# A change to a kernel

A Trainium2 kernel in Tile. Each change is traced through the code before it is run; then its result is given, and at the end why.

## The inputs

The reference program's inputs, by name, type and shape:

~~~text
x: float32 [2, 128, 256]
ctx_1024: float32 [2, 2048, 128]
mask_BxS2_bf1: bool [2, 2048]
L0_xattn_Wq: float32 [256, 2048]
L0_xattn_Wk: float32 [128, 1024]
L0_xattn_Wv: float32 [128, 1024]
L0_xattn_Wo: float32 [2048, 256]
L0_attn_W_in: float32 [256, 512]
L0_attn_conv_w: float32 [256, 256, 4]
L0_attn_conv_b: float32 [256]
L0_attn_W_x: float32 [256, 160]
L0_attn_W_dt: float32 [128, 256]
L0_attn_b_dt: float32 [256]
L0_attn_A_log: float32 [256, 16]
L0_attn_D: float32 [256]
L0_attn_W_out: float32 [256, 256]
L0_ffn_w1: float32 [1024, 256]
L0_ffn_w2: float32 [256, 1024]
L1_xattn_Wq: float32 [256, 256]
L1_xattn_bq: float32 [256]
L1_xattn_Wk: float32 [128, 256]
L1_xattn_bk: float32 [256]
L1_xattn_Wv: float32 [128, 256]
L1_xattn_bv: float32 [256]
L1_xattn_Wkv_dca: float32 [128, 512]
L1_xattn_bkv_dca: float32 [512]
L1_xattn_qn_w: float32 [16]
L1_xattn_qn_b: float32 [16]
L1_xattn_kn_w: float32 [16]
L1_xattn_kn_b: float32 [16]
L1_xattn_kn_dca_w: float32 [16]
L1_xattn_kn_dca_b: float32 [16]
L1_xattn_Wo: float32 [256, 256]
L1_xattn_bo: float32 [256]
L1_attn_qkv: float32 [256, 768]
L1_attn_o_proj: float32 [256, 256]
L1_attn_gamma: float32 [256]
L1_attn_beta: float32 [256]
L1_ffn_gate_W_packed: int32 [2048, 128]
L1_ffn_gate_scales: float32 [2048, 8]
L1_ffn_up_W_packed: int32 [2048, 128]
L1_ffn_up_scales: float32 [2048, 8]
L1_ffn_down_W_packed: int32 [256, 1024]
L1_ffn_down_scales: float32 [256, 64]
L2_xattn_Wq: float32 [256, 2048]
L2_xattn_Wk: float32 [128, 1024]
L2_xattn_Wv: float32 [128, 1024]
L2_xattn_Wo: float32 [2048, 256]
L2_attn_q_w: float32 [256, 256]
L2_attn_q_b: float32 [256]
L2_attn_k_w: float32 [256, 256]
L2_attn_k_b: float32 [256]
L2_attn_v_w: float32 [256, 256]
L2_attn_v_b: float32 [256]
L2_attn_o_w: float32 [256, 256]
L2_attn_o_b: float32 [256]
L2_attn_q_norm_gamma: float32 [16]
L2_attn_q_norm_beta: float32 [16]
L2_attn_k_norm_gamma: float32 [16]
L2_attn_k_norm_beta: float32 [16]
L2_ffn_norm_w: float32 [256]
L2_ffn_router_w: float32 [32, 256]
L2_ffn_w1: float32 [32, 256, 256]
L2_ffn_w2: float32 [32, 128, 256]
L2_ffn_sg: float32 [256, 256]
L2_ffn_su: float32 [256, 256]
L2_ffn_sd: float32 [256, 256]
L3_xattn_Wq: float32 [256, 2048]
L3_xattn_Wk: float32 [128, 1024]
L3_xattn_Wv: float32 [128, 1024]
L3_xattn_Wo: float32 [2048, 256]
L3_attn_in_proj_w: float32 [1288, 256]
L3_attn_out_proj_w: float32 [256, 512]
L3_attn_D: float32 [8]
L3_attn_dt_bias: float32 [8]
L3_attn_A_log: float32 [8]
L3_attn_bnorm_w: float32 [128]
L3_attn_cnorm_w: float32 [128]
L3_attn_ln_w: float32 [256]
L3_attn_ln_b: float32 [256]
L3_ffn_gate_w: float32 [8, 256]
L3_ffn_w13: float32 [8, 512, 256]
L3_ffn_w2: float32 [8, 256, 256]
L3_ffn_sw1: float32 [256, 256]
L3_ffn_sw2: float32 [256, 256]
L3_ffn_sw3: float32 [256, 256]
L3_ffn_expert_bias: float32 [8]
~~~

## The kernel

This version passes the check below. Parts that the changes do not touch are left out, as marked.

~~~python
import math
from contextlib import ExitStack
import numpy as np
import concourse.bass as bass
import concourse.tile as tile
from concourse import mybir
from concourse.masks import make_identity
F32 = mybir.dt.float32
F16 = mybir.dt.float16
BF16 = mybir.dt.bfloat16
I32 = mybir.dt.int32
U8 = mybir.dt.uint8
FP8 = mybir.dt.float8e4
AF = mybir.ActivationFunctionType
ALU = mybir.AluOpType
AX = mybir.AxisListType
P = 128
B = 2
T = 128
D = 256
S = 2048
NCH = 16
NEG = -1e30
RND = 1.5 * 2.0**23
SIZE = {F32: 4, I32: 4, mybir.dt.uint32: 4, F16: 2, BF16: 2, U8: 1}
XSLOTS = ((64, 8), (1024, 3))
SLOTS = ((64, 56), (512, 10), (1024, 11), (2048, 10), (4096, 13))
NE, NP, NT = 5, 2, 6
LAG, FREE = 4, 15
HI = (1, 1)
OS = 1
EXC = 0
HPX, HPB, HPS = 0, 0, 0
XS, XV, BG = 2, 2, 3
MXW = "xattn2"
PACE = {}
def bc(ap, axis, n):
    ap = ap.unsqueeze(axis)
    shape = list(ap.shape)
    shape[axis] = n
    return ap.to_broadcast(shape)
class Net:
    def __init__(self, tc, ctx, I):
        self.tc, self.nc, self.I = tc, tc.nc, I
        nc = self.nc
        self.c = ctx.enter_context(tc.tile_pool(name="cst", bufs=1))
        self.s = ctx.enter_context(tc.tile_pool(name="wrk", bufs=1))
        self.pp = ctx.enter_context(tc.tile_pool(name="psm", bufs=1, space=bass.MemoryType.PSUM))
        self.dr = ctx.enter_context(tc.tile_pool(name="drm", bufs=1, space=bass.MemoryType.DRAM))
        self.n = 0
        self.cx, self.kv, self.streams, self.done, self.busy = {}, {}, {}, set(), False
        self.idf = self.const("idf", [P, P], F32)
        make_identity(nc, self.idf)
        self.idb = self.const("idb", [P, P], BF16)
        nc.vector.tensor_copy(self.idb, self.idf)
        self.idh = self.const("idh", [P, P], F16)
        nc.vector.tensor_copy(self.idh, self.idf)
        self.ident = {F32: self.idf, BF16: self.idb, F16: self.idh}
        self.ones = self.const("ones", [P, P], F32)
        nc.gpsimd.memset(self.ones, 1.0)
        self.b14 = self.const("b14", [P, 1], F32)
        nc.gpsimd.memset(self.b14, 10.0 * math.log(2.0))
        self.oneb = self.const("oneb", [P, P], BF16)
        nc.gpsimd.memset(self.oneb, 1.0)
        self.iota = self.const("iota", [P, 32], F32)
        nc.gpsimd.iota(self.iota, [[1, 32]], base=0, channel_multiplier=0, allow_small_or_imprecise_dtypes=True)
        self.bmask = self.const("bmask", [P, 8], F32)
        nc.gpsimd.memset(self.bmask, 1.0)
        nc.gpsimd.affine_select(out=self.bmask, in_=self.bmask, compare_op=ALU.is_ge, fill=0.0, base=0,
                                pattern=[[-16, 8]], channel_multiplier=1)
        nc.gpsimd.affine_select(out=self.bmask, in_=self.bmask, compare_op=ALU.is_ge, fill=0.0, base=15,
                                pattern=[[16, 8]], channel_multiplier=-1)
        self.up = self.const("up", [P, P], F32)
        self.low = self.const("low", [P, P], F32)
        self.cmask = self.const("cmask", [P, P], F32)
        for m, base, step, cm, on, off in ((self.up, 0, 1, -1, 1.0, 0.0), (self.low, -1, -1, 1, 1.0, 0.0),
                                           (self.cmask, 0, -1, 1, 0.0, NEG)):
            nc.gpsimd.memset(m, on)
            nc.gpsimd.affine_select(out=m, in_=m, compare_op=ALU.is_ge, fill=off, base=base, pattern=[[step, P]],
                                    channel_multiplier=cm)
        self.fold = self.const("fold", [P, 64], F32)
        nc.vector.tensor_tensor(self.fold, self.idf[:, :64], self.idf[:, 64:], ALU.add)
    def name(self, s):
        self.n += 1
        return f"{s}_{self.n}"
    def const(self, tag, shape, dt):
        return self.c.tile(shape, dt, tag=tag, name=tag)
    def t(self, tag, shape, dt=F32, bufs=1):
        n = SIZE[dt]
        for k in shape[1:]:
            n *= k
        if self.th[3]:
            size, num = next((s, k) for s, k in XSLOTS if n <= s)
            return self.s.tile([P] + list(shape[1:]), dt, tag=f"x{size}", name=self.name(tag), bufs=num)[: shape[0]]
        size, num = next((s, k) for s, k in SLOTS if n <= s)
        return self.s.tile([P] + list(shape[1:]), dt, tag=f"s{size}", name=self.name(tag), bufs=num)[: shape[0]]
    def x_tile(self, b):
        return self.c.tile([P, D], F32, tag=f"x{b}", name=self.name("x"), bufs=2)
    def ps(self, shape=(P, 512), dt=F32):
        tag, k = (("xs", XS), ("bg", BG))[self.th[2]]
        return self.pp.tile(list(shape), dt, tag=tag, name=self.name(tag), bufs=k)
    def acc(self, shape):
        tag, k = (("xv", XV), ("bav", 1))[self.th[2]]
        return self.pp.tile(list(shape), F32, tag=tag, name=self.name(tag), bufs=k)
    def mm(self, out, lhsT, rhs, start, stop):
        self.nc.tensor.matmul(out, lhsT, rhs, start=start, stop=stop)
    def mm3(self, out, lh, ll, rh, rl, start, stop):
        self.mm(out, lh, rh, start, False)
        self.mm(out, lh, rl, False, False)
        self.mm(out, ll, rh, False, stop)
    def tr(self, out, in_):
        n = in_.shape[0]
        self.nc.tensor.transpose(out, in_, self.ident[in_.dtype][:n, :n])
    def split(self, src, hi, lo, scale=None, hi_eng="act", lo_eng="dve"):
        nc = self.nc
        if hi_eng == "act":
            if scale is None:
                nc.scalar.copy(hi, src)
            else:
                nc.scalar.mul(hi, src, scale)
        elif scale is None:
            nc.vector.tensor_copy(hi, src)
        else:
            nc.vector.tensor_scalar(hi, src, scale, None, ALU.mult)
        if scale is not None:
            nc.vector.scalar_tensor_tensor(lo, src, scale, hi, ALU.mult, ALU.subtract)
        elif lo_eng == "pool":
            nc.gpsimd.tensor_tensor(lo, src, hi, ALU.subtract)
        else:
            nc.vector.tensor_tensor(lo, src, hi, ALU.subtract)
    def load(self, tag, name, shape, dt=F32, bufs=1, src=None):
        t = self.t(tag, shape, dt, bufs)
        self.nc.sync.dma_start(t, self.I[name] if src is None else src)
        return t
    def rstd(self, out, var, eps, scale=1.0, tag="rs"):
        nc = self.nc
        n, p = var.shape[-1], var.shape[0]
        h = self.t(f"{tag}h{n}", [P, n], bufs=2)[:p]
        t = self.t(f"{tag}t{n}", [P, n], bufs=2)[:p]
        r = self.t(f"{tag}r{n}", [P, n], bufs=2)[:p]
        nc.vector.tensor_scalar(h, var, 0.5 * scale, 0.5 * eps, ALU.mult, ALU.add)
        ti, ri = t.bitcast(I32), r.bitcast(I32)
        nc.vector.tensor_scalar(ti, h.bitcast(I32), 1, None, ALU.arith_shift_right)
        nc.vector.tensor_scalar(ri, ti, -1.0, float(0x5F3759DF - (1 << 22) - (1 << 31)), ALU.mult, ALU.add)
        for k in range(3):
            if n == 1:
                nc.vector.scalar_tensor_tensor(t, r, h, r, ALU.mult, ALU.mult)
            else:
                nc.vector.tensor_tensor(t, r, r, ALU.mult)
                nc.vector.tensor_tensor(t, t, h, ALU.mult)
            nc.vector.scalar_tensor_tensor(out if k == 2 else r, t, 1.5, r, ALU.subtract, ALU.mult)
    def ln(self, out, x, b, eps=1e-5):
        nc = self.nc
        st = self.t("lnst", [P, 6])
        mv = self.t("lnmv", [P, 2])
        r = self.t("lnr", [P, 1])
        nc.vector.bn_stats(st, x)
        nc.vector.bn_aggr(mv, st)
        self.rstd(r, mv[:, 1:2], eps)
        nc.vector.tensor_scalar(out, x, mv[:, 0:1], r, ALU.subtract, ALU.mult)
    def xnorm(self, x, b):
        xn = self.t("xn", [P, D], bufs=2)
        self.ln(xn, x, b)
        return xn
    def transT(self, src, b, n=2):
        ps = self.ps([P, n, T])
        for k in range(n):
            self.tr(ps[:, k], src[:, k * P : (k + 1) * P])
        return ps
    def xT32(self, xn, b):
        ps = self.transT(xn, b)
        o = self.t("xT", [P, 2, T], bufs=2)
        self.nc.scalar.copy(o, ps)
        return o
    def xT16(self, xn, b):
        ps = self.transT(xn, b)
        h = self.t("xTh", [P, 2, T], F16, bufs=2)
        l = self.t("xTl", [P, 2, T], F16, bufs=2)
        self.split(ps, h, l)
        return h, l
    def prep_ctx(self, b):
        nc = self.nc
        idx = self.t("idx", [P, NCH])
        nc.gpsimd.iota(idx, [[1, NCH]], base=0, channel_multiplier=NCH, allow_small_or_imprecise_dtypes=True)
        I = self.I
        m8 = self.load("m8", "", [P, NCH], U8, src=I["maskN"][b])
        cn = [self.load("cn", "", [P, 8, P], src=I["ctxN"][b][:, 8 * k : 8 * k + 8]) for k in range(2)]
        hs = [slice(1024 * k, 1024 * k + 1024) for k in range(2)]
        mr = [self.load("mr", "", [P, 1024], U8, src=I["maskR"][b : b + 1, h].to_broadcast([P, 1024])) for h in hs]
        cT = [self.load("cT", "", [P, 1024], src=I["ctxT"][b][:, h]) for h in hs]
        mf = self.t("mf", [P, NCH])
# ... lines 192 to 195 left out
        mn = self.t("mn", [P, 1])
        nc.vector.tensor_reduce(mn, key, AX.X, ALU.min)
        ps = self.ps()
        self.tr(ps[:1, :P], mn)
        m1 = self.t("m1", [1, 1])
        nc.vector.tensor_reduce(m1, ps[:1, :P], AX.X, ALU.min)
        self.mm(ps[:, 256:257], self.ones[:1, :], m1, True, True)
        oh = self.t("oh", [P, NCH])
# ... lines 204 to 213 left out
        for k in range(2):
            cs = self.t("cs", [P, 1024])
            nc.vector.tensor_copy(cs, row.to_broadcast([P, 1024]))
            nc.vector.copy_predicated(cs, mr[k], cT[k])
            self.split(cs, h[:, hs[k]], l[:, hs[k]], lo_eng="pool")
        yield 8
        for k in range(2):
            js = slice(8 * k, 8 * k + 8)
            nc.vector.tensor_tensor(cn[k], cn[k], bc(mf[:, js], 2, P), ALU.mult)
            self.split(cn[k], ah[:, js, :P], al[:, js], lo_eng="pool")
        nc.vector.tensor_copy(ah[:, :, P], mf)
# ... lines 225 to 227 left out
    def wait(self, key):
        while key not in self.done:
            yield 1
    def xattn(self, b, x, L):
        nc = self.nc
        cTh, cTl, cah, cal = self.cx[b]
        I = self.I
# ... lines 235 to 238 left out
        xt = lambda tag, sh, dt=F32, k=1: self.s.tile(sh, dt, tag=tag, name=self.name(tag), bufs=k)
        ya = xt("xya", [P, D], F32, 2)
        def wload(g):
            s = st[g]
            s["wq"] = xt("xwq", [P, 2, D], F32, 2)
            nc.sync.dma_start(s["wq"], I[f"{L}_Wq"][:, :, g * D : (g + 1) * D])
            s["wk"] = xt("xwk", [P, P], F32, 2)
            nc.sync.dma_start(s["wk"], I[f"{L}_WkT"][:, g])
        def wload2(g):
            s = st[g]
            s["wv"] = xt("xwv", [P, P], F32, 2)
            nc.sync.dma_start(s["wv"], I[f"{L}_Wv"][:, g])
            s["wo"] = xt("xwo", [P, 2, D], F32, 2)
            nc.sync.dma_start(s["wo"], I[f"{L}_Wo"][:, 2 * g : 2 * g + 2])
        def qproj(g):
            s = st[g]
            wq = s.pop("wq")
            xg = self.pp.tile([P, 2 * T], F32, tag="xv", name=self.name("xv"), bufs=XV)
            for i in range(2):
                for c in range(2):
                    self.mm(xg[:, i * T : (i + 1) * T], wq[:, c, i * P : (i + 1) * P], xT[:, c], c == 0, c == 1)
            s["q32"] = xt("xq", [P, 2 * T], F32, 2)
            nc.scalar.copy(s["q32"], xg)
        def qk(g):
            s = st[g]
            xg = self.pp.tile([P, 2 * T], F32, tag="xv", name=self.name("xv"), bufs=XV)
            self.mm(xg, s.pop("wk"), s.pop("q32"), True, True)
            qh = xt("xqh", [P, 2 * T], F16, 2)
            ql = xt("xql", [P, 2 * T], F16, 2)
            self.split(xg, qh, ql)
            s["q"] = qh, ql
        def scores(h, k):
            qh, ql = (z[:, (h % 2) * T : (h % 2 + 1) * T] for z in st[h // 2]["q"])
            if k == 0:
                hd[h]["mx"] = xt("xmx", [P, 4], F32, 3)
            S_ = hd[h]["S", k] = xt("xE", [P, 1024], F32, NE)
            for a in range(2):
                pt = self.ps()
                r = slice(1024 * k + 512 * a, 1024 * k + 512 * a + 512)
                self.mm3(pt, qh, ql, cTh[:, r], cTl[:, r], True, True)
                nc.vector.tensor_scalar(S_[:, 512 * a : 512 * a + 512], pt, 1.0, -3e38, ALU.mult, ALU.max,
                                        accum_out=hd[h]["mx"][:, 2 * k + a : 2 * k + a + 1])
        def expo(h, k):
            if k == 0:
                m = xt("xm", [P, 2], F32, 3)
                nc.vector.tensor_reduce(m[:, :1], hd[h]["mx"], AX.X, ALU.max)
                nc.vector.tensor_scalar(m[:, 1:], m[:, :1], -sc, 10.0 * math.log(2.0), ALU.mult, ALU.add)
                hd[h]["m"] = m
            ex = hd[h].pop(("S", k))
            nc.scalar.activation(ex, ex, AF.Exp, bias=hd[h]["m"][:, 1:], scale=sc)
            hl = xt("xP", [P, 2, 1024], F16, NP)
            self.split(ex, hl[:, 0], hl[:, 1], hi_eng="act" if HI[k] else "dve", lo_eng="pool")
            pT = hd[h][k] = xt("xPT", [P, 16, T], F16, NT)
            nc.sync.dma_start(pT, hl.rearrange("p a s -> p (a s)"), transpose=True)
        def av(h, k):
            pT = hd[h].pop(k)
            if k == 0:
                hd[h]["pa"] = self.pp.tile([P, P + 1], F32, tag="xv", name=self.name("xv"), bufs=XV)
            pa = hd[h]["pa"]
            for j in range(8):
                c = 8 * k + j
                self.mm(pa, pT[:, j], cah[:, c], c == 0, False)
                self.mm(pa[:, :P], pT[:, j], cal[:, c], False, False)
                self.mm(pa, pT[:, 8 + j], cah[:, c], False, c == NCH - 1)
            if k == 0:
                return
            rs = xt("xrs", [P, 1], F32, 2)
            nc.vector.tensor_scalar(rs, pa[:, P:], 1e-30, None, ALU.max)
            nc.vector.reciprocal(rs, rs)
            if h % 2 == 0:
                st[h // 2]["o"] = xt("xo", [P, 2, P], F32, 2)
            nc.scalar.mul(st[h // 2]["o"][:, h % 2], pa[:, :P], rs)
        def otr(g):
            o = st[g].pop("o")
            xg = self.pp.tile([P, 2 * T], F32, tag="xv", name=self.name("xv"), bufs=XV)
            for i in range(2):
                self.tr(xg[:, i * T : (i + 1) * T], o[:, i])
            st[g]["oc"] = xt("xoc", [P, 2 * T], F32, 1)
            nc.scalar.copy(st[g]["oc"], xg)
        def vproj(g):
            xg = self.pp.tile([P, 2 * T], F32, tag="xv", name=self.name("xv"), bufs=XV)
            self.mm(xg, st[g].pop("wv"), st[g].pop("oc"), True, True)
            st[g]["OT"] = xt("xOT", [P, 2 * T], F32, 1)
            nc.scalar.copy(st[g]["OT"], xg)
        def oproj(g):
            OT, wo = st[g].pop("OT"), st[g].pop("wo")
            xg = self.pp.tile([P, D], F32, tag="xv", name=self.name("xv"), bufs=XV)
            for i in range(2):
                self.mm(xg, OT[:, i * T : (i + 1) * T], wo[:, i], i == 0, i == 1)
            out = self.x_tile(b) if g == 7 else ya
            nc.vector.tensor_tensor(out, xg, ya if g else x, ALU.add)
            return out
        ok = lambda h: 0 <= h < 16
# ... lines 332 to 336 left out
        for h in range(16 + LAG + 4):
            e = h - LAG
            if h % 2 == 0 and ok(h):
                if ok(h + 4):
                    wload(h // 2 + 2)
# ... lines 342 to 344 left out
            if ok(h - 1):
                expo(h - 1, 0)
            if ok(h) and ok(h + 2 - h % 2):
                (qk if h % 2 else qproj)(h // 2 + 1)
            if ok(e):
                av(e, 0)
            yield 3.3
            if e % 2 == 0 and ok(e - 2):
                otr(e // 2 - 1)
            if e % 2 and ok(e - 3):
                vproj((e - 3) // 2)
            if e % 2 == 0 and ok(e - 4):
                xo = oproj(e // 2 - 2)
            if ok(h):
                scores(h, 1)
            if ok(h - 1):
                expo(h - 1, 1)
            if ok(e):
                av(e, 1)
            if h == FREE:
                self.busy = False
                self.done.add("first")
            yield 3.3
        yield 2
        return xo
    def softplus(self, out, z, tag):
        nc = self.nc
        sh = list(z.shape)
        e, s, s2, p = (self.t(f"{tag}{k}", sh) for k in range(4))
        nc.vector.scalar_tensor_tensor(e, z, -1.0, z, ALU.mult, ALU.max)
        nc.scalar.activation(e, e, AF.Exp, scale=-1.0)
        nc.vector.tensor_scalar(s, e, 2.0, None, ALU.add)
        nc.vector.reciprocal(s, s)
        nc.vector.tensor_tensor(s, s, e, ALU.mult)
        nc.vector.tensor_tensor(s2, s, s, ALU.mult)
        nc.vector.tensor_scalar(p, s2, 1.0 / 13, None, ALU.mult)
        for k in (11, 9, 7, 5, 3):
            nc.vector.scalar_tensor_tensor(p, p, 1.0 / k, s2, ALU.add, ALU.mult)
        nc.vector.scalar_tensor_tensor(p, p, 1.0, s, ALU.add, ALU.mult)
        nc.vector.tensor_scalar(e, z, 0.0, None, ALU.max)
        nc.vector.scalar_tensor_tensor(out, p, 2.0, e, ALU.mult, ALU.add)
    def mamba(self, b, x):
        nc = self.nc
        t = lambda tag, sh, dt=F32: self.t(f"ma_{tag}", sh, dt)
        I = self.I
        vec = self.load("ma_vec", "L0a_vec", [P, 2, 19])
        Win = self.load("ma_Win", "L0a_Win", [P, 2, 512])
        conv = [self.load("ma_conv", "", [P, 4, D], src=I["L0a_conv"][:, c]) for c in range(2)]
        Wx = self.load("ma_Wx", "L0a_Wx", [P, 2, 192])
        Wdt = self.load("ma_Wdt", "L0a_Wdt", [P, D])
        Wout = self.load("ma_Wout", "L0a_Wout", [P, 2, D])
        cb, bdt, Dv = vec[:, :, 0], vec[:, :, 1], vec[:, :, 2]
        A = t("A", [P, 2, 16])
        nc.vector.tensor_scalar(A, vec[:, :, 3:], 88.7, None, ALU.min)
        nc.scalar.activation(A, A, AF.Exp)
        dm = t("dm", [P, 2, 16])
        nc.vector.reciprocal(dm, A)
        nc.vector.tensor_scalar(dm, dm, 200.0, None, ALU.mult)
        nc.vector.tensor_scalar(A, A, -1.0, None, ALU.mult)
        sel = t("sel", [64, 32], F16)
        nc.vector.tensor_tensor(sel, self.idf[:64, :32], self.idf[:64, 32:64], ALU.add)
        xn = self.xnorm(x, b)
        xT = self.xT32(xn, b)
        yield 5
        ps = self.ps([P, 4, T])
        for n in range(4):
            for c in range(2):
                self.mm(ps[:, n], Win[:, c, n * P : (n + 1) * P], xT[:, c], c == 0, c == 1)
        xcp = t("xcp", [P, 2, T + 3])
        nc.vector.memset(xcp[:, :, 0:3], 0.0)
        nc.scalar.copy(xcp[:, :, 3:], ps[:, 0:2])
        sr = t("sr", [P, 2, T])
        th = t("th", [P, 2, T])
        nc.scalar.activation(th, ps[:, 2:4], AF.Tanh, scale=0.5)
        nc.vector.scalar_tensor_tensor(sr, th, 1.0, ps[:, 2:4], ALU.add, ALU.mult)
        yield 4
        pc = self.ps([P, 2, T])
        for o in range(2):
            for c in range(2):
                for k in range(4):
                    self.mm(pc[:, o], conv[c][:, k, o * P : (o + 1) * P], xcp[:, c, k : k + T],
                            c == 0 and k == 0, c == 1 and k == 3)
        xs = t("xs", [P, 2, T])
        nc.vector.tensor_tensor(xs, pc, bc(cb, 2, T), ALU.add)
        th2 = t("th2", [P, 2, T])
        u = t("u", [P, 2, T])
        nc.scalar.activation(th2, xs, AF.Tanh, scale=0.5)
        nc.vector.tensor_scalar(u, xs, 0.5, None, ALU.mult)
        nc.vector.scalar_tensor_tensor(u, th2, 1.0, u, ALU.add, ALU.mult)
        yield 6
        pd = self.ps([P, 2, T])
        for c in range(2):
            self.mm(pd[:, 0], Wx[:, c, 0:P], u[:, c], c == 0, c == 1)
        for c in range(2):
            self.mm(pd[:64, 1], Wx[:, c, P : P + 64], u[:, c], c == 0, c == 1)
        dl = t("dl", [P, T])
        nc.scalar.copy(dl, pd[:, 0])
        bch = t("bch", [64, T], F16)
        nc.vector.tensor_copy(bch, pd[:64, 1])
        nc.vector.tensor_tensor(bch[32:64], pd[32:64, 1], bch[32:64], ALU.subtract)
        pe = self.ps([P, 2, T])
        for o in range(2):
            self.mm(pe[:, o], Wdt[:, o * P : (o + 1) * P], dl, True, True)
        z = t("z", [P, 2, T])
        nc.vector.tensor_tensor(z, pe, bc(bdt, 2, T), ALU.add)
        de = t("de", [P, 2, T])
        self.softplus(de, z, "ma_sp")
        du = t("du", [P, 2, T])
        nc.vector.tensor_tensor(du, de, u, ALU.mult)
        y = t("y", [P, 2, T])
        yield 12
        def bcast(n0):
            pb = self.ps([P, 4, T])
            for k in range(4):
                self.mm(pb[:, k], sel[:, n0 + k : n0 + k + 1].to_broadcast([64, P]), bch, True, True)
            return pb
        f = lambda a: a.rearrange("p n t -> p (n t)")
        for o in range(2):
            for half in range(2):
                n0 = 8 * half
                dA = t("dA", [P, 8, T])
                hB = t("hB", [P, 8, T])
                nc.vector.memset(dA[:, :, 0:1], 0.0)
                for n in range(8):
                    nc.vector.tensor_scalar(dA[:, n, 1:], de[:, o, 1:], dm[:, o, n0 + n : n0 + n + 1],
                                            A[:, o, n0 + n : n0 + n + 1], ALU.min, ALU.mult)
                nc.scalar.activation(dA[:, :, 1:], dA[:, :, 1:], AF.Exp)
                for n in range(0, 8, 4):
                    nc.vector.tensor_tensor(hB[:, n : n + 4], bcast(n0 + n), bc(du[:, o], 1, 4), ALU.mult)
                yield 4
                nc.vector.tensor_tensor_scan(f(hB), f(dA), f(hB), 0.0, ALU.mult, ALU.add)
                for n in range(0, 8, 4):
                    nc.vector.tensor_tensor(hB[:, n : n + 4], bcast(16 + n0 + n), hB[:, n : n + 4], ALU.mult)
                yh = t("yh", [P, T]) if half else y[:, o]
                nc.vector.tensor_reduce(yh, hB.rearrange("p n t -> p t n"), AX.X, ALU.add)
                if half:
                    nc.vector.tensor_tensor(y[:, o], y[:, o], yh, ALU.add)
                yield 5
            nc.vector.scalar_tensor_tensor(y[:, o], u[:, o], Dv[:, o : o + 1], y[:, o], ALU.mult, ALU.add)
        nc.vector.scalar_tensor_tensor(y, y, 0.5, sr, ALU.mult, ALU.mult)
        po = self.ps([P, D])
        for c in range(2):
            self.mm(po, y[:, c], Wout[:, c], c == 0, False)
        for c in range(2):
            self.mm(po[:, c * P : (c + 1) * P], xs[:, c], self.idf, False, c == 1)
        xo = self.x_tile(b)
        nc.vector.tensor_tensor(xo, po, x, ALU.add)
        yield 3
        return xo
    def prep_bit(self):
        nc = self.nc
        w = {}
        for i, (k, q, n) in enumerate((("w1", 2, 1024), ("w2", 8, D))):
            hf = [self.load("bt_w", "", [P, q // 2, n], src=self.I[f"L0f_{k}"][:, z * q // 2 : (z + 1) * q // 2])
                  .rearrange("p q n -> p (q n)") for z in range(2)]
            s = self.t("bt_s", [P, 2], bufs=2)
            for z in range(2):
                nc.vector.tensor_reduce(s[:, z : z + 1], hf[z], AX.X, ALU.add, apply_absolute_value=True)
            nc.vector.tensor_tensor(s[:, 0:1], s[:, 0:1], s[:, 1:2], ALU.add)
            pm = self.ps([P, 1])
            self.mm(pm, self.ones, s[:, 0:1], True, True)
            mean = self.const(f"bt_mean{i}", [P, 1], F32)
            nc.vector.tensor_scalar(mean, pm, 1.0 / (1024 * D), 1e-5, ALU.mult, ALU.max)
            sc = self.t("bt_sc", [P, 1], bufs=2)
            nc.vector.reciprocal(sc, mean)
            q8 = self.t(f"bt_{k}", [P, q, n], BF16)
            qf = q8.rearrange("p q n -> p (q n)")
            for z in range(2):
                nc.gpsimd.tensor_scalar(hf[z], hf[z], sc, RND, ALU.mult, ALU.add)
                nc.gpsimd.tensor_scalar(hf[z], hf[z], -RND, 1.0, ALU.add, ALU.mult)
                nc.gpsimd.tensor_scalar(qf[:, 1024 * z : 1024 * z + 1024], hf[z], 1.0, -1.0, ALU.min, ALU.max)
                yield 6
            w[k], w["m" + k] = q8, mean
        self.bw = w
        self.done.add("bit")
    def actquant(self, src, b, tag, n):
        nc = self.nc
        am = self.t(f"{tag}am", [P, 1])
        nc.vector.tensor_reduce(am, src, AX.X, ALU.max, apply_absolute_value=True)
        nc.vector.tensor_scalar(am, am, 1e-5, None, ALU.max)
        sc = self.t(f"{tag}sc", [P, 1])
        nc.vector.reciprocal(sc, am)
        nc.vector.tensor_scalar(sc, sc, 127.0, None, ALU.mult)
        nc.vector.tensor_scalar(am, am, 1.0 / 127.0, None, ALU.mult)
        q = self.t(f"{tag}q", [P, n], BF16)
        r = self.t(f"{tag}r", [P, n])
        nc.vector.tensor_scalar(r, src, sc, RND, ALU.mult, ALU.add)
        nc.vector.tensor_scalar(q, r, -RND, 127.0, ALU.add, ALU.min)
        return q, am
    def bitffn(self, b, x):
# ... lines 535 to 540 left out
        qT = self.t("bfqT", [P, 2, T], BF16)
        nc.scalar.copy(qT, pt)
        yield from self.wait("bit")
        w = self.bw
# ... lines 545 to 548 left out
        for o in range(2):
# ... lines 550 to 553 left out
            nc.vector.tensor_scalar(h[:, r], ph, am, None, ALU.mult)
            nc.scalar.activation(h2[:, r], ph, AF.Square, scale=am)
            self.gelu2(h[:, r], h[:, r], h2[:, r])
        yield 6
# ... lines 558 to 561 left out
        q2T = self.t("bfq2T", [P, 8, T], BF16)
        nc.scalar.copy(q2T, pt)
        yield 6
        py = self.ps([P, D])
        for k in range(8):
            self.mm(py, q2T[:, k], w["w2"][:, k], k == 0, k == 7)
        nc.vector.scalar_tensor_tensor(am2, am2, 0.5, w["mw2"], ALU.mult, ALU.mult)
        xo = self.x_tile(b)
        nc.vector.scalar_tensor_tensor(xo, py, am2, x, ALU.mult, ALU.add)
        yield 3
        return xo
    def gelu2(self, out, h, h2):
        nc = self.nc
        nc.vector.tensor_scalar(h2, h2, 0.044715, 1.0, ALU.mult, ALU.add)
        nc.vector.tensor_tensor(h2, h2, h, ALU.mult)
        nc.scalar.activation(h2, h2, AF.Tanh, scale=0.7978845608028654)
        nc.vector.scalar_tensor_tensor(out, h2, 1.0, h, ALU.add, ALU.mult)
    def center(self, w, n):
        nc = self.nc
        p = w.shape[0]
        g = w.rearrange("p (h d) -> p h d", d=16)
        m = self.t("ctr", [P, n], bufs=2)[:p]
        nc.vector.tensor_reduce(m, g, AX.X, ALU.add)
        nc.vector.tensor_scalar(m, m, 1.0 / 16, None, ALU.mult)
        nc.vector.tensor_tensor(g, g, bc(m, 2, 16), ALU.subtract)
    def ln16(self, k, g, bt, tag):
        nc = self.nc
        p = k.shape[0]
        k3 = k.rearrange("p (h d) -> p h d", d=16)
        sq = self.t(f"{tag}sq", [P, D])[:p]
        nc.scalar.activation(sq, k, AF.Square)
        v = self.t(f"{tag}v", [P, 16])[:p]
        nc.vector.tensor_reduce(v, sq.rearrange("p (h d) -> p h d", d=16), AX.X, ALU.add)
        self.rstd(v, v, 1e-6, 1.0 / 16)
        nc.vector.tensor_tensor(k3, k3, bc(v, 2, 16), ALU.mult)
        nc.vector.tensor_tensor(k3, k3, bc(g[:p], 1, 16), ALU.mult)
        nc.vector.tensor_tensor(k3, k3, bc(bt[:p], 1, 16), ALU.add)
    def prep_x1(self):
        nc = self.nc
        I = self.I
        bk = self.t("x1_bk", [P, D])
        nc.sync.dma_start(bk, I["L1x_bk"].to_broadcast([P, D]))
        self.center(bk, 16)
        wt = self.load("x1_wst", "L1x_kv", [P, 512])
        self.center(wt[:, :D], 16)
        wh = self.t("x1_kvh", [P, 512], F16)
        wl = self.t("x1_kvl", [P, 512], F16)
        self.split(wt, wh, wl, scale=256.0, hi_eng="dve")
        self.xw = self.dr.tile([P, 3, D], F32, tag="x1w", name="x1w")
        for b in range(B):
            KS = self.dr.tile([8, P, S], F16, tag=f"x1k{b}", name=f"x1k{b}")
            VS = self.dr.tile([8, P, NCH, 34], F32, tag=f"x1v{b}", name=f"x1v{b}")
            DS = self.dr.tile([P, 2, 2, 8, 16], F32, tag=f"x1d{b}", name=f"x1d{b}")
            KR = KS.rearrange("r (i k e) s -> k (r i) e s", i=2, k=4)
            nc.sync.dma_start(KR[3], I["ones16"].to_broadcast([16, 16, S]))
            V = [self.t("x1_V", [P, 4, 4, 34]) for _ in range(2)]
            for v in V:
                nc.vector.memset(v.rearrange("p r j (i e) -> p (r j i) e", e=17)[:, :, 16:17], 1.0)
            for a in range(4):
# ... lines 621 to 624 left out
                K = self.t("x1_K", [P, 4, D])
# ... lines 626 to 640 left out
                nc.scalar.activation(sq, K, AF.Square)
                nc.vector.tensor_reduce(v, sq.rearrange("p j (h d) -> p (j h) d", d=16), AX.X, ALU.add)
                self.rstd(v, v, 1e-6, 1.0 / 16)
                K3 = K.rearrange("p j (h d) -> p (j h) d", d=16)
                nc.gpsimd.tensor_tensor(K3, K3, bc(v, 2, 16), ALU.mult)
                yield 4
                for hf in range(2):
# ... lines 648 to 656 left out
            if b == 0:
                w = self.t("x1_w", [P, 3, D])
                nc.sync.dma_start(w[:, :2], I["L1x_Wq"])
                nc.sync.dma_start(w[:, 2], I["L1x_vec"][:, :D].to_broadcast([P, D]))
                self.center(w.rearrange("p c d -> p (c d)"), 48)
                nc.sync.dma_start(self.xw, w)
                Wd = self.load("x1_Wd", "L1x_kvd", [P, 512])
                bd = self.t("x1_bd", [P, 512])
                nc.sync.dma_start(bd, I["L1x_vec"][:, D : 3 * D].to_broadcast([P, 512]))
                kdn = self.t("x1_kdn", [P, 32])
                nc.sync.dma_start(kdn, I["L1x_vec2"][:, 320:352].to_broadcast([P, 32]))
                self.center(Wd[:, :D], 16)
                self.center(bd[:, :D], 16)
                rep = self.t("x1_rep", [16, 8, 16])
                nc.vector.tensor_copy(rep, bc(self.idf[:16, :16], 1, 8))
                yield 4
            cD = self.load("x1_cD", "", [P, 16], src=I["ctxD"][b])
# ... lines 674 to 678 left out
            KD = self.t("x1_KD", [P, 2, 2, 8, 16])
            for hf in range(2):
                pk = self.ps([P, 16])
                self.tr(pk, kv[:, hf * P : (hf + 1) * P])
                nc.vector.tensor_tensor(KD[:, 0, hf], bc(pk, 1, 8), bc(self.bmask, 2, 16), ALU.mult)
                pv = self.ps([P, P])
                self.mm(pv, rep.rearrange("p a k -> p (a k)"), kv[:, D + hf * P : D + (hf + 1) * P], True, True)
                nc.vector.tensor_tensor(KD[:, 1, hf], pv.rearrange("p (h d) -> p h d", d=16), bc(self.bmask, 2, 16), ALU.mult)
            nc.sync.dma_start(DS, KD)
            self.kv[b] = KS, VS, DS
            self.done.add(f"x1{b}")
            yield 4
    def prep_sa(self):
        nc = self.nc
        self.sw = self.dr.tile([2, P, 3, D], F32, tag="saw", name="saw")
        for i, k in enumerate("qk"):
            w = self.t("sa_w", [P, 3, D])
            nc.sync.dma_start(w[:, :2], self.I[f"L2a_{k}"])
            nc.sync.dma_start(w[:, 2], self.I["L2a_vec"][:, D * i : D * i + D].to_broadcast([P, D]))
            self.center(w.rearrange("p c d -> p (c d)"), 48)
            nc.sync.dma_start(self.sw[i], w)
            yield 4
        self.done.add("sa")
    def x1(self, b, x):
        nc = self.nc
        I = self.I
        M = P - 1
        t = lambda tag, sh, dt=F32: self.t(f"x1_{tag}", sh, dt)
        Wo = self.load("x1_Wo", "L1x_Wo", [P, 2, D])
        vec = t("vec", [P, 608])
        nc.sync.dma_start(vec[:, :352], I["L1x_vec2"].to_broadcast([P, 352]))
        nc.sync.dma_start(vec[:, 352:], I["L1x_vec"][:, 3 * D :].to_broadcast([P, D]))
        w = {k: vec[:, D + 16 * i : D + 16 * i + 16] for i, k in enumerate(("qw", "qb", "kw", "kb"))}
        w["bo"], w["bv"] = vec[:, :D], vec[:, 352:]
# ... lines 713 to 718 left out
        KD = self.load("x1_KD", "", [P, 2, 2, 8, 16], src=DSd)
        KD, VD = KD[:, 0], KD[:, 1]
# ... lines 721 to 728 left out
        qb = t("qb", [P, 16])
        nc.vector.tensor_tensor(qa, q3, bc(w["kb"], 1, 16), ALU.mult)
        nc.vector.tensor_reduce(qb, qa, AX.X, ALU.add)
        nc.vector.tensor_tensor(qa, q3, bc(w["kw"], 1, 16), ALU.mult)
        QS = t("QS", [P, 16, 64], F16)
        nc.vector.memset(QS[:, :, 50:], 0.0)
# ... lines 735 to 739 left out
        QB = t("QB", [P, 8, 2, T], F16)
        nc.gpsimd.memset(QB[0:64, :, 1], 0.0)
        nc.gpsimd.memset(QB[64:128, :, 0], 0.0)
        yield 8
        def stackq(r0, n):
            pt = self.ps([P, n, T], F16)
            for r in range(n):
                self.tr(pt[:, r], QS[:, 2 * (r0 + r) : 2 * (r0 + r) + 2].rearrange("p a e -> p (a e)"))
            nc.vector.tensor_copy(QB[0:64, r0 : r0 + n, 0], pt[0:64])
            nc.scalar.copy(QB[64:128, r0 : r0 + n, 1], pt[64:128])
        stackq(0, 8)
        pt = self.transT(q, b)
        qT = t("qT", [P, 2, T])
        nc.scalar.copy(qT, pt)
        pd = self.ps([P, 16, 16])
        for hf in range(2):
            self.mm(pd[:, 8 * hf : 8 * hf + 8], qT[:, hf], KD[:, hf].rearrange("p h k -> p (h k)"), True, True)
        md = t("md", [P, 16])
        ed = t("ed", [P, 16, 16])
        nc.vector.tensor_reduce(md, pd, AX.X, ALU.max)
        nc.vector.tensor_tensor(ed, pd, bc(md, 2, 16), ALU.subtract)
        nc.scalar.activation(ed, ed, AF.Exp, scale=0.25)
        nc.vector.tensor_reduce(md, ed, AX.X, ALU.add)
        nc.vector.reciprocal(md, md)
        nc.vector.tensor_tensor(ed, ed, bc(md, 2, 16), ALU.mult)
        pt = self.transT(ed.rearrange("p h k -> p (h k)"), b)
        eT = t("eT", [P, 2, T])
        nc.scalar.copy(eT, pt)
        po = self.ps([P, D])
        for hf in range(2):
# ... lines 770 to 776 left out
        V = {}
        def maxima(r, a):
            if a == 0:
                ks[r] = t("KS", [P, NCH, P], F16)
                nc.sync.dma_start(ks[r].rearrange("p j s -> p (j s)"), KSd[r])
            i, a = divmod(a, 4)
            pt = self.ps([P, 4, P])
            self.mm(pt[:, :, :M], QB[:, r, i], ks[r][:, 4 * a : 4 * a + 4, :M], True, True)
            nc.vector.tensor_reduce(mx[:, 2 * r + i, a : a + 1], pt[:, :, :M], AX.XY, ALU.max)
        def setmax(r):
            h = slice(2 * r, 2 * r + 2)
            nc.vector.tensor_reduce(m[:, h], mx[:, h], AX.X, ALU.max, negate=True)
            nc.vector.tensor_copy(QS[:, h, 50], m[:, h])
            nc.vector.tensor_tensor(QS[:, h, 51], m[:, h], QS[:, h, 50], ALU.subtract)
            stackq(r, 1)
        OT = []
        def weigh(r, a):
            if a == 0:
                V[r] = t("V", [P, NCH * 34 + 16])
                nc.sync.dma_start(V[r][:, : NCH * 34], VSd[r].rearrange("p j e -> p (j e)"))
                nc.gpsimd.memset(V[r][:, NCH * 34 :], 0.0)
                if r % 4 == 0:
                    OT.append(self.acc([P, 4, T]))
            pa = OT[-1]
            pt = self.ps([P, 2, 2, T])
            for k in range(2):
                self.mm(pt[:M, k], ks[r][:, 2 * a + k, :M], QB[:, r], True, True)
            e = t("e", [P, 2, 2, T])
            nc.scalar.activation(e[:M], pt[:M], AF.Exp, scale=0.25)
            for k in range(2):
                for i in range(2):
                    g = 32 * (2 * k + i)
                    o = 34 * (2 * a + k) + 17 * i
                    nc.tensor.matmul(pa[g : g + 32, r % 4], V[r][:M, o : o + 32], e[:M, k, i],
                                     start=(a == 0), stop=(a == 7), tile_position=(0, g))
            if r % 4 == 3 and a == 7:
                o = t("OT", [P, 4, T])
                nc.scalar.copy(o, pa)
                OT[-1] = o
        for r in range(10):
# ... lines 817 to 828 left out
        for r in range(8):
            self.mm(pf[:, 2 * r : 2 * r + 2].rearrange("p a e -> p (a e)"), OT[r // 4][:, r % 4], self.fold, True, True)
        nc.vector.reciprocal(md, pf[:, :, 16])
        o = t("o", [P, D])
        o3 = o.rearrange("p (h d) -> p h d", d=16)
        nc.vector.tensor_tensor(o3, pf[:, :, :16], bc(md, 2, 16), ALU.mult)
        nc.vector.tensor_tensor(o, o, od, ALU.add)
        oT = self.xT32(o, b)
        py = self.ps([P, D])
        for c in range(2):
            self.mm(py, oT[:, c], Wo[:, c], c == 0, c == 1)
        xo = self.x_tile(b)
        nc.vector.tensor_tensor(xo, py, w["bo"], ALU.add)
        nc.vector.tensor_tensor(xo, xo, x, ALU.add)
        yield 6
        return xo
    def causal(self, b, x):
# ... lines 846 to 849 left out
        vec = t("vec", [P, 2, D])
        nc.sync.dma_start(vec, self.I["L1a_vec"].to_broadcast([P, 2, D]))
        xn = self.xnorm(x, b)
        xa = t("xa", [P, D])
# ... lines 854 to 862 left out
        qk = t("qk", [P, 4, T])
        nc.scalar.copy(qk, pq)
        pv = self.ps([P, D])
        for c in range(2):
            self.mm(pv, xT[:, c], qkv[c][:, 512:], c == 0, c == 1)
        v = t("v", [P, D])
        nc.scalar.copy(v, pv)
        pc = self.ps([P, T])
        for c in range(2):
# ... lines 872 to 876 left out
        nc.vector.tensor_tensor(e, pc, self.cmask, ALU.add)
        nc.vector.tensor_reduce(m, e, AX.X, ALU.max)
        nc.vector.tensor_scalar(m, m, -1.0 / 16, None, ALU.mult)
        nc.scalar.activation(e, e, AF.Exp, bias=m, scale=1.0 / 16, accum_out=s)
        nc.vector.reciprocal(s, s)
        pt = self.transT(e, b, 1)
        eT = t("eT", [P, T])
        nc.scalar.copy(eT, pt[:, 0])
        yield 5
        po = self.ps([P, D])
# ... lines 887 to 890 left out
        oT = self.xT32(o, b)
        py = self.ps([P, D])
        for c in range(2):
            self.mm(py, oT[:, c], wo[:, c], c == 0, c == 1)
        xo = self.x_tile(b)
        nc.vector.tensor_tensor(xo, py, xn, ALU.add)
        yield 6
        return xo
    def dequant(self, W, c, a, sc, q):
# ... lines 900 to 906 left out
        w = self.t("fp_w", [P, q, 2, n])
        s3 = bc(sc.rearrange("p (q n) -> p q n", q=q), 2, 2)
        for z in range(q):
            nc.vector.scalar_tensor_tensor(w[:, z], f[:, z, :2], 4096.0, s3[:, z], ALU.mult, ALU.mult)
        w = w.rearrange("p q e n -> p (q e n)")
        hi, lo = (W[:, i].rearrange("p e n -> p (e n)") for i in range(2))
        nc.scalar.copy(hi, w)
        nc.gpsimd.tensor_tensor(lo, w, hi, ALU.subtract)
    def prep_fp4(self):
        nc = self.nc
        I = self.I
        self.fw = {k: self.dr.tile([4, P, 2, 2, 512], F16, tag=f"fw_{k}", name=f"fw_{k}") for k in "gud"}
        for blk in range(4):
            for k in "gud":
# ... lines 921 to 923 left out
                for g in range(8):
                    if k == "d":
                        src = I["L1f_ds"].rearrange("(q g) n -> g q n", g=8)[g : g + 1, 2 * blk : 2 * blk + 2]
                        nc.sync.dma_start(sc.rearrange("p (q n) -> p q n", q=2)[16 * g : 16 * g + 16],
                                          src.to_broadcast([16, 2, D]))
                    else:
                        nc.sync.dma_start(sc[16 * g : 16 * g + 16], I[f"L1f_{k}s"][g : g + 1, r].to_broadcast([16, 512]))
                a = self.t("fp_a", [P, 512], I32)
                W = self.t("fp_W", [P, 2, 2, 512], F16)
                self.dequant(W, c, a, sc, 2 if k == "d" else 1)
                nc.sync.dma_start(self.fw[k][blk], W)
                yield 6
        self.done.add("fp4")
    def fp4ffn(self, b, x):
# ... lines 938 to 946 left out
        yield from self.wait("fp4")
        py = self.acc([P, D])
        for n in range(0, 16, 4):
            W = {k: self.load("fp_W", "", [P, 2, 2, 512], F16, src=self.fw[k][n // 4]) for k in "gud"}
# ... lines 951 to 960 left out
            nc.scalar.mul(g, pg, 1.0 / 64)
            nc.scalar.activation(g2, pg, AF.Square, scale=1.0 / 64)
            yield 4
            self.gelu2(g, g, g2)
# ... lines 965 to 970 left out
            for i in range(4):
                self.mm3(py, ih[:, i], il[:, i], w[:, 0, i], w[:, 1, i], n + i == 0, n + i == 15)
            yield 5
        xo = self.x_tile(b)
        nc.vector.scalar_tensor_tensor(xo, py, 1.0 / (64 * 16), x, ALU.mult, ALU.add)
        yield 2
        return xo
    def selfattn(self, b, x):
# ... lines 979 to 981 left out
        vec = t("vec", [P, 576])
        nc.sync.dma_start(vec[:, :512], self.I["L2a_vec"][:, 512:].to_broadcast([P, 512]))
        nc.sync.dma_start(vec[:, 512:], self.I["L2a_vec2"].to_broadcast([P, 64]))
        w["bv"], w["bo"] = vec[:, :D], vec[:, D:512]
        for i, k in enumerate(("qg", "qb", "kg", "kb")):
# ... lines 987 to 1005 left out
        qT = t("qT", [P, 2, T])
        nc.scalar.copy(qT, pt)
        pk = self.transT(r["k"], b)
        KB = [t("KB", [P, 8, T]) for _ in range(2)]
        for hf in range(2):
            nc.vector.tensor_tensor(KB[hf], bc(pk[:, hf], 1, 8), bc(self.bmask, 2, T), ALU.mult)
        E = []
        m = t("m", [P, 16])
        s = t("s", [P, 16])
        for hf in range(2):
            e = t("e", [P, 8, T])
            for a in range(2):
# ... lines 1018 to 1020 left out
                self.mm(pc, qT[:, hf], KB[hf][:, z].rearrange("p h t -> p (h t)"), True, True)
                nc.vector.tensor_reduce(m[:, hs], pc, AX.X, ALU.max)
                nc.vector.tensor_tensor(e[:, z], pc, bc(m[:, hs], 2, T), ALU.subtract)
            nc.scalar.activation(e, e, AF.Exp, scale=0.25)
            nc.vector.tensor_reduce(s[:, 8 * hf : 8 * hf + 8], e, AX.X, ALU.add)
            E.append(e)
            yield 7
        nc.vector.reciprocal(s, s)
        po = self.acc([P, D])
        for h in range(0, 16, 4):
            pt = self.ps([P, 4, T])
            for i in range(4):
                self.tr(pt[:, i], E[h // 8][:, h % 8 + i])
            eT = t("eT", [P, 4, T])
            nc.scalar.copy(eT, pt)
            for i in range(4):
                d = slice(16 * (h + i), 16 * (h + i) + 16)
                self.mm(po[:, d], eT[:, i], r["v"][:, d], True, True)
            yield 3
        o = t("o", [P, 16, 16])
        nc.vector.tensor_tensor(o, po.rearrange("p (h d) -> p h d", d=16), bc(s, 2, 16), ALU.mult)
        oT = self.xT32(o.rearrange("p h d -> p (h d)"), b)
        py = self.ps([P, D])
# ... lines 1044 to 1087 left out
        nc.vector.tensor_reduce(m, pl, AX.X, ALU.max, negate=True)
        nc.scalar.activation(p, pl, AF.Exp, bias=m, accum_out=s)
# ... lines 1090 to 1103 left out
        py = self.acc([P, D])
        ps = self.ps([P, 2, 2, P])
# ... lines 1106 to 1127 left out
    def topidx(self, val, b):
        nc = self.nc
        m8 = self.t("m8", [P, 8])
        i8 = self.t("i8", [P, 8], mybir.dt.uint32)
        ix = self.t("ix", [P, 8])
        nc.vector.max(m8, val)
        nc.vector.max_index(i8, m8, val)
        nc.vector.tensor_copy(ix, i8)
        return ix
    def ssd(self, b, x):
# ... lines 1138 to 1150 left out
        nc.vector.tensor_scalar(w["A"], w["A"], -1.0, None, ALU.mult)
# ... lines 1152 to 1158 left out
        def proj(i):
            p = self.ps([P, cols[i][1]])
            for c in range(2):
                self.mm(p, uT[:, c], win[i][:, c], c == 0, c == 1)
            return p
# ... lines 1164 to 1176 left out
        nc.vector.tensor_tensor(dts, dts, w["A"], ALU.mult)
        R = t("R", [P, 8, T])
# ... lines 1179 to 1185 left out
        nc.scalar.activation(zz, pz, AF.Tanh, scale=0.5)
# ... lines 1187 to 1190 left out
        G = t("G", [P, T])
        nc.vector.tensor_tensor(G, pg, self.up, ALU.mult)
        yield 6
        E = t("E", [P, 8, T])
# ... lines 1195 to 1200 left out
        py = self.ps()
# ... lines 1202 to 1220 left out
    def qdq(self, out, v, n, eng2):
# ... lines 1222 to 1224 left out
        A = self.t("qd_A", [P, n * 32])
        v3 = v.rearrange("p (n k) -> p n k", k=32)
        nc.vector.tensor_reduce(am, v3, AX.X, ALU.max, apply_absolute_value=True)
# ... lines 1228 to 1238 left out
    def prep_mx(self):
        nc = self.nc
        self.mw = {}
        for k, n in (("w13", 8), ("w2", 4)):
            W = self.mw[k] = self.dr.tile([n, P, 2, 512], BF16, tag=f"mw_{k}", name=f"mw_{k}")
# ... lines 1244 to 1257 left out
    def mx(self, b, x):
# ... lines 1259 to 1272 left out
        nc.scalar.activation(sc, pl, AF.Tanh, scale=0.5)
# ... lines 1274 to 1278 left out
        DG = t("DG", [P, 2, 8, T], BF16)
# ... lines 1280 to 1292 left out
        def route(r):
            q = t("q", [P, 2, D], BF16)
            self.qdq(q.rearrange("p k d -> p (k d)"), r.rearrange("p k d -> p (k d)"), 16, nc.vector)
            M = []
# ... lines 1297 to 1305 left out
        M = route(r)
# ... lines 1307 to 1319 left out
        M = route(h)
        yield 8
        py = self.acc([P, D])
        ps = self.ps([P, 2, 2, P])
# ... lines 1324 to 1364 left out
    def other(self):
        return self.streams.get(1 - self.th[4], [0, 0, None, False])
    def swap(self):
        if self.th[4] is not None:
            self.th[2] = 1 if self.other()[2] != 1 else 0
# ... lines 1370 to 1385 left out
    def xattn0(self, b, x):
        return self.xattn(b, x, "L0")
    def xattn2(self, b, x):
        return self.xattn(b, x, "L2")
    def xattn3(self, b, x):
        return self.xattn(b, x, "L3")
    def back(self):
        for f in (lambda: self.prep_ctx(1), self.prep_bit, self.prep_x1, self.prep_sa, self.prep_fp4, self.prep_mx):
            self.th[6] = PACE.get((getattr(f, "__name__", "ctx"), 2), 1.0)
            if f == self.prep_mx and MXW:
                yield from self.wait(MXW)
            yield from f()
    def run(self, out):
        self.O = out
        self.drive([self.prep_ctx(0)])
        self.drive([self.chain(0), self.chain(1), self.back()])
def layout(inputs):
    A = {k: np.asarray(v) for k, v in inputs.items()}
# ... lines 1404 to 1419 left out
    def rows(w, q):
        return w.reshape(q, P, -1).transpose(1, 0, 2)
# ... lines 1422 to 1454 left out
    def pairs(g, u):
        return rows(np.stack([g.reshape(D, 2, P), u.reshape(D, 2, P)], 2).reshape(D, 512), 2)
# ... lines 1457 to 1472 left out
def kernel(**inputs):
    import concourse.bacc as bacc
    from concourse.bass_utils import run_bass_kernel_spmd
    arrays = layout(inputs)
    nc = bacc.Bacc("TRN2", target_bir_lowering=False, num_devices=1)
    I = {k: nc.dram_tensor(f"in_{k}", v.shape, mybir.dt.from_np(v.dtype), kind="ExternalInput").ap() for k, v in arrays.items()}
    out = nc.dram_tensor("out", (B, T, D), F32, kind="ExternalOutput").ap()
    with tile.TileContext(nc, schedule_with_timeline_sim=True) as tc:
        with ExitStack() as ctx:
            Net(tc, ctx, I).run(out)
    r = run_bass_kernel_spmd(nc, [{f"in_{k}": v for k, v in arrays.items()}], core_ids=[0])
    return r.results[0]["out"]
~~~

## The check

Each version is built for the chip and then run in the instruction-level simulator with its race detector on. The run must end, and the outputs must be finite and agree with the reference within bounds. A version can fail by a data race, a semaphore race, a deadlock, NaN or inf, wrong values, a read of memory that it has not written, or a refusal by the build. The simulator fills memory that was never written with NaN and refuses most reads of bytes that still belong to an earlier tile. Tile gives a tile its slot at its first write; tiles of one tag take their slots in the order in which the code first writes them, while other ready work may be reordered; a deadlock over slots is found when the kernel is built.

## Change 1, to the kernel above

~~~diff
--- before.py
+++ after.py
@@ -34,6 +34,7 @@
 XS, XV, BG = 2, 2, 3
 MXW = "xattn2"
 PACE = {}
+MC = (1, 1, 1, 1)
 def bc(ap, axis, n):
     ap = ap.unsqueeze(axis)
     shape = list(ap.shape)
@@ -451,37 +452,41 @@
         self.softplus(de, z, "ma_sp")
         du = t("du", [P, 2, T])
         nc.vector.tensor_tensor(du, de, u, ALU.mult)
-        y = t("y", [P, 2, T])
+        Du = t("Du", [P, 2, T])
+        nc.vector.tensor_tensor(Du, u, bc(Dv, 2, T), ALU.mult)
         yield 12
-        def bcast(n0):
-            pb = self.ps([P, 4, T])
-            for k in range(4):
-                self.mm(pb[:, k], sel[:, n0 + k : n0 + k + 1].to_broadcast([64, P]), bch, True, True)
-            return pb
+        def bcast(tag, n0):
+            o = t(tag, [P, 8, T])
+            for a in (0, 4):
+                pb = self.ps([P, 4, T])
+                for k in range(4):
+                    n = n0 + a + k
+                    self.mm(pb[:, k], sel[:, n : n + 1].to_broadcast([64, P]), bch, True, True)
+                nc.scalar.copy(o[:, a : a + 4], pb)
+            return o
         f = lambda a: a.rearrange("p n t -> p (n t)")
-        for o in range(2):
-            for half in range(2):
-                n0 = 8 * half
+        py = self.acc([P, 2, T])
+        self.mm(py, self.idf, Du, True, False)
+        for half in range(2):
+            n0 = 8 * half
+            Bn = bcast("Bn", n0)
+            Cn = bcast("Cn", 16 + n0)
+            for o in range(2):
                 dA = t("dA", [P, 8, T])
                 hB = t("hB", [P, 8, T])
-                nc.vector.memset(dA[:, :, 0:1], 0.0)
+                nc.gpsimd.memset(dA[:, :, 0:1], 0.0)
+                nc.vector.tensor_tensor(dA[:, :, 1:], bc(de[:, o, 1:], 1, 8), bc(dm[:, o, n0 : n0 + 8], 2, T - 1), ALU.min)
                 for n in range(8):
-                    nc.vector.tensor_scalar(dA[:, n, 1:], de[:, o, 1:], dm[:, o, n0 + n : n0 + n + 1],
-                                            A[:, o, n0 + n : n0 + n + 1], ALU.min, ALU.mult)
-                nc.scalar.activation(dA[:, :, 1:], dA[:, :, 1:], AF.Exp)
-                for n in range(0, 8, 4):
-                    nc.vector.tensor_tensor(hB[:, n : n + 4], bcast(n0 + n), bc(du[:, o], 1, 4), ALU.mult)
+                    nc.scalar.activation(dA[:, n, 1:], dA[:, n, 1:], AF.Exp, scale=A[:, o, n0 + n : n0 + n + 1])
+                nc.gpsimd.tensor_tensor(hB, Bn, bc(du[:, o], 1, 8), ALU.mult)
                 yield 4
                 nc.vector.tensor_tensor_scan(f(hB), f(dA), f(hB), 0.0, ALU.mult, ALU.add)
-                for n in range(0, 8, 4):
-                    nc.vector.tensor_tensor(hB[:, n : n + 4], bcast(16 + n0 + n), hB[:, n : n + 4], ALU.mult)
-                yh = t("yh", [P, T]) if half else y[:, o]
-                nc.vector.tensor_reduce(yh, hB.rearrange("p n t -> p t n"), AX.X, ALU.add)
-                if half:
-                    nc.vector.tensor_tensor(y[:, o], y[:, o], yh, ALU.add)
+                (nc.gpsimd if MC[2 * half + o] else nc.vector).tensor_tensor(hB, hB, Cn, ALU.mult)
+                for n in range(8):
+                    self.mm(py[:, o], self.idf, hB[:, n], False, half + o == 2 and n == 7)
                 yield 5
-            nc.vector.scalar_tensor_tensor(y[:, o], u[:, o], Dv[:, o : o + 1], y[:, o], ALU.mult, ALU.add)
-        nc.vector.scalar_tensor_tensor(y, y, 0.5, sr, ALU.mult, ALU.mult)
+        y = t("y", [P, 2, T])
+        nc.vector.scalar_tensor_tensor(y, py, 0.5, sr, ALU.mult, ALU.mult)
         po = self.ps([P, D])
         for c in range(2):
             self.mm(po, y[:, c], Wout[:, c], c == 0, False)
~~~

### Trace

1. The diff, hunk by hunk.
- Hunk 1 adds the constant `MC = (1, 1, 1, 1)`.
- Hunk 2a drops the early `y`, adds `Du` [P,2,T] fp32, 1024 bytes, tag s1024.
- Hunk 2b: `bcast` now copies two PSUM tiles (tag xs or bg) by ScalarE into an SBUF tile [P,8,T], 4096 bytes, tag s4096.
- Hunk 2c adds `py = self.acc([P, 2, T])` (tag xv or bav), seeded by an identity matmul of `Du`.
- Hunk 2d swaps the loops (half outside, o inside), moves the memset and two multiplies to GpSimd, and applies `A` as the activation's scale.
- Hunk 2e replaces the reduce by 8 identity matmuls per trip into `py[:, o]`; `y` is written once from `py`.

2. Is the decay unchanged? Before: exp(min(de, dm) * A). After: `ALU.min` of `bc(de[:, o, 1:], 1, 8)` [P,8,127] and `bc(dm[:, o, n0 : n0 + 8], 2, T - 1)` [P,8,127], then `AF.Exp, scale=A[:, o, n0 + n : n0 + n + 1]`. Trip half 0, o 0 uses columns 0..7; the last trip, half 1, o 1, uses 8..15 of 16. The scale is a [P,1] fp32 SBUF pointer, which the Trainium skill, "ScalarE: Activation LUTs", lists as a form of scale. The memset writes column 0, the min columns 1..127, so `f(dA)` is whole before the scan.

3. Do the broadcasts select the same rows? `Bn` takes n = 0..7 then 8..15; `Cn` takes 16..23 then 24..31; `sel` has 32 columns. These match the old `bcast(n0 + n)` and `bcast(16 + n0 + n)`. Both halves, `o[:, 0:4]` and `o[:, 4:8]`, are written by `nc.scalar.copy` before return. `pb` is 4 x 128 x 4 = 2048 bytes, one bank. `Bn` and `Cn` are only read inside the o loop, so o = 1 sees the same values as o = 0.

4. Are GpSimd's operands legal? `hB`, `Bn`, `Cn`, `du` and `dA` all come from `self.t`, which is SBUF; the ScalarE copy in `bcast` is what keeps PSUM off this engine. With `MC` all 1, index 2*half+o = 0..3 always picks GpSimd. Its neighbours on the queue: memset of `dA`, `hB = Bn * du`, then `hB * Cn`. The last reads what the VectorE scan wrote, on identical partitions; these are tile dependencies that Tile tracks and guards with semaphores.

5. Does the accumulation in `py` follow the written bits? `py` is 256 fp32 columns, 1024 bytes, inside one bank. `self.mm(py, self.idf, Du, True, False)` has K = 128, M = 128, 256 moving columns. The Trainium skill, "PSUM — Partial Sum Buffer", states that a first matmul clears the bits of its bank and quadrants, then sets them on the columns it writes; later matmuls without the flag add where the bit is set. All 256 columns on all four quadrants are set. The 32 later matmuls carry start False: trip (0,0) adds into columns 0..127, (0,1) into 128..255, (1,0) and (1,1) again. Each o gets Dv*u plus 16 states, the old sum. The page's warning concerns a second first-flag matmul in the same bank; the `pb` matmuls have it, but a PSUM tile is padded to a bank and `py` is live throughout, so they sit in other banks.

6. Is the stop flag a hazard? `half + o == 2 and n == 7` is true only on the very last matmul, which writes `py[:, 1]`. Columns 0..127 never receive a stop of their own. The same page measures the last flag as having no effect on data or bits. The group was opened once over the whole tile and is closed once, before `scalar_tensor_tensor(y, py, 0.5, sr, ...)` reads it. That instruction has one PSUM input. How start and stop are matched across sub-ranges, the Trainium skill does not say.

7. Precision and `Du`. The sums now go through fp32 matmuls with an identity into fp32 PSUM. `Du` is written by `tensor_tensor(Du, u, bc(Dv, 2, T), ALU.mult)`, with `Dv` [P,2] broadcast over T, before the matmul. Only the order of addition differs, and possibly the PE's fp32 rounding, which `Win` and `Wout` products in this function already carry.

8. Can the new PSUM holder deadlock? Banks: XS 2 + XV 2 + BG 3 + bav 1 = 8; no tag is added. `py` holds one slot from the seed matmul across eight yields. `acc` and `ps` index on the same `self.th[2]`: 1 gives bav (1 slot) with bg, 0 gives xv (2 slots) with xs. With bav, `pb` comes from bg, so mamba never waits on its own tag. With xv, a concurrent `xattn` of the other batch uses xv directly: `pa` is held from `av(e, 0)` to `av(e, 1)` while `otr`, `vproj` or `oproj` need a second xv tile. If `py` took one xv slot then, `pa` held the other and `otr` would wait; `av(e, 1)` does not depend on `otr`, and mamba's chain needs no further xv tile, though it would need xs tiles shared with `scores`. The printed `swap` gives `1 if self.other()[2] != 1 else 0`, so the two chains hold opposite sets when swapped. `chain` and `drive`, which decide when, are left out. `fp4ffn`, `selfattn` and `weigh` hold an `acc` tile across yields through the same selector, so the selector is built for such holders, but the pairing for mamba is not printed.

9. Do SBUF slots run out? Pool sizes are fixed by `SLOTS`, so the total is unchanged. s4096 has 13 slots. Mamba formerly had `Win`, two `conv` tiles (all released before the loop) and `dA`, `hB`. Now the loop needs `Bn`, `Cn`, `dA`, `hB` together: 4 instead of 2, against 3 at the function's start. Each `dA` is released after its scan, each `hB` after its matmuls, `Bn`/`Cn` after o = 1. Two chains in mamba at once need 8. Among the background holders: `prep_ctx` loads 4 (`cn`, `cT`) plus `cs`; `prep_bit` holds 2 `hf` and 2 `q8`; the contexts in `self.cx` are allocated in lines left out. The peak cannot be formed exactly. In s1024, `Du` is released after the seed matmul and `y` now starts later, so the loop holds one tile fewer.

10. Removed blocks. The VectorE reduce, the `yh` add and the `Dv` fold carried only Tile-generated waits. `y` is fully written by one instruction before `self.mm(po, y[:, c], ...)`. The yields are unchanged in number and weight, so the interleaving of streams stays.

11. Weighing. No fault follows from the printed lines. The possible ones, in order of being met: a slot deadlock at build over s4096 or bav/xv (steps 8, 9), then an objection to the group with sub-range writes (step 6). The riskiest new access is the accumulation into `py[:, o]` with start False, closed by `self.mm(py, self.idf, Du, True, False)`, which sets every bit of the tile. The version is expected to pass.

Verdict before the run: it passes the check (chance of passing: 73 in 100).

### Result

The version passed the check.

## Why change 1 passed

A near version produced NaN or inf:

~~~text
NonfiniteError: dt.float32@ma_de_854_3873_set+1:[[256, 128], [1, 127]]_scaled_and_biased has 5916 nonfinite elements, 36.392716535433074%
~~~

From that version to this one:

~~~diff
--- before.py
+++ after.py
@@ -399,4 +399,7 @@
         nc.vector.tensor_scalar(A, vec[:, :, 3:], 88.7, None, ALU.min)
         nc.scalar.activation(A, A, AF.Exp)
+        dm = t("dm", [P, 2, 16])
+        nc.vector.reciprocal(dm, A)
+        nc.vector.tensor_scalar(dm, dm, 200.0, None, ALU.mult)
         nc.vector.tensor_scalar(A, A, -1.0, None, ALU.mult)
         sel = t("sel", [64, 32], F16)
@@ -473,6 +476,7 @@
                 hB = t("hB", [P, 8, T])
                 nc.gpsimd.memset(dA[:, :, 0:1], 0.0)
+                nc.vector.tensor_tensor(dA[:, :, 1:], bc(de[:, o, 1:], 1, 8), bc(dm[:, o, n0 : n0 + 8], 2, T - 1), ALU.min)
                 for n in range(8):
-                    nc.scalar.activation(dA[:, n, 1:], de[:, o, 1:], AF.Exp, scale=A[:, o, n0 + n : n0 + n + 1])
+                    nc.scalar.activation(dA[:, n, 1:], dA[:, n, 1:], AF.Exp, scale=A[:, o, n0 + n : n0 + n + 1])
                 nc.gpsimd.tensor_tensor(hB, Bn, bc(du[:, o], 1, 8), ALU.mult)
                 yield 4
~~~

The change moves the product with `A` into the activation: `AF.Exp, scale=A[:, o, n0 + n : n0 + n + 1]`. The Trainium skill, "ScalarE: Activation LUTs", states that the scale is applied in fp32 before the lookup. The code caps `vec[:, :, 3:]` at 88.7 before its Exp, so |A| can reach about 3.3e38, near the fp32 maximum of about 3.4e38. A `de` above roughly 1.02 then overflows the product.

The rule comes from the code. `dm` is 200/|A|, and `tensor_tensor(dA[:, :, 1:], bc(de...), bc(dm...), ALU.min)` runs first, so the product is about -200 at the lowest. The kernel before the change did the same with `ALU.min, ALU.mult`.

The near version has neither `dm` nor the min and passes `de[:, o, 1:]` directly. Its message names `ma_de`, 128 x 127 = 16256 elements, `_scaled_and_biased`, 5916 nonfinite, 36.39%: de times A, likely -inf.

Message and skill part here: the page measures exp of -Inf as 0, which exp(-200) also rounds to in fp32. The near version's failure is therefore likely the simulator's finiteness check alone; the chip was not run.

The second risk, `py[:, o]` accumulated with start False, is closed by `self.mm(py, self.idf, Du, True, False)`, which sets the written bits on all 256 columns.

The trace in hindsight. The forecast was right. Steps 2 and 5 decided it. Step 2 showed the min kept ahead of the scaled Exp, but treated it as equal arithmetic and never named the overflow it prevents; step 11 ranked the accumulation as riskiest instead.

Step 9's "`prep_bit` holds 2 `hf` and 2 `q8`" is true as a peak, reached once w2's `q8` is written; before that it holds at most 3. Step 9 is false in "the loop holds one tile fewer": `u`, also 1024 bytes, was read by the old `Dv` fold inside the loop and is now last read before it, so with `y` gone as well the loop holds two s1024 tiles fewer.

Steps 8 and 9 rested on left-out `chain`, `drive` and context allocations. The pass settles, for build and simulator only, the slot deadlock over xv/bav and s4096 and step 6's doubt about the single stop flag.

To carry over. When a multiply that followed a clamp is folded into an activation's `scale`, check that the clamp still precedes the activation and bound input times scale against the fp32 range, since the scaled value is formed before the function.
